# A change to a kernel

A Trainium2 kernel in Tile for eight cores. Each change is traced through the code before it is run; then its result is given, and at the end why.

## The inputs

From the reference program:

~~~python
kernel_name = 'mk_xattn_seq_d2_seqx_r2_b4c051'
~~~

The reference program's inputs, by name, type and shape, before any split over the cores:

~~~text
x: bfloat16 [4, 1024, 512]
ctx_1024: bfloat16 [4, 64, 512]
L0_xattn_Wq_s: bfloat16 [16, 512, 32]
L0_xattn_bq_s: bfloat16 [16, 32]
L0_xattn_Wk_s: bfloat16 [16, 512, 32]
L0_xattn_bk_s: bfloat16 [16, 32]
L0_xattn_Wv_s: bfloat16 [16, 512, 32]
L0_xattn_bv_s: bfloat16 [16, 32]
L0_xattn_W1: bfloat16 [512, 512]
L0_xattn_b1: bfloat16 [512]
L0_xattn_g1: bfloat16 [512]
L0_xattn_be1: bfloat16 [512]
L0_xattn_Wq_c: bfloat16 [16, 512, 32]
L0_xattn_bq_c: bfloat16 [16, 32]
L0_xattn_Wk_c: bfloat16 [16, 512, 32]
L0_xattn_bk_c: bfloat16 [16, 32]
L0_xattn_Wv_c: bfloat16 [16, 512, 32]
L0_xattn_bv_c: bfloat16 [16, 32]
L0_xattn_W2: bfloat16 [512, 512]
L0_xattn_b2: bfloat16 [512]
L0_xattn_g2: bfloat16 [512]
L0_xattn_be2: bfloat16 [512]
L0_xattn_g3: bfloat16 [512]
L0_xattn_be3: bfloat16 [512]
L0_xattn_Wf1: bfloat16 [512, 2048]
L0_xattn_bf1: bfloat16 [2048]
L0_xattn_Wf2: bfloat16 [2048, 512]
L0_xattn_bf2: bfloat16 [512]
L1_xattn_Wt: bfloat16 [512, 512]
L1_xattn_bt: bfloat16 [512]
L1_xattn_Wv: bfloat16 [512, 512]
L1_xattn_bv: bfloat16 [512]
L1_xattn_Wg: bfloat16 [512, 1024]
L1_xattn_bg: bfloat16 [512]
L1_xattn_gamma: bfloat16 [512]
L1_xattn_beta: bfloat16 [512]
~~~

## The kernel

This version passes the check below.

~~~python
import numpy as np
import ml_dtypes
from concourse import mybir, bass
from concourse.libnrt import PhysicalAddress, get_dma_mask_from_physical, logical_to_physical_core_id
F = mybir.ActivationFunctionType
A = mybir.AluOpType
AX = mybir.AxisListType
BF = mybir.dt.bfloat16
F32 = mybir.dt.float32
SC = float(np.sqrt(32.0))
SAFE = 1e30
def input_shard_spec():
    b = (("core_a", "core_b"), None, None)
    return {"x": b, "ctx_1024": b}
def phys_of(arm, rank):
    return logical_to_physical_core_id(arm.logical - arm.logical % 8 + rank, arm.node_id_4, trn_type="TRN2")
def xfer(arm, rank, src, dst, sem, n):
    m = get_dma_mask_from_physical(arm.pa.phys, phys_of(arm, rank))
    es = [e for e in range(16) if m >> e & 1][:n]
    assert len(es) == n
    pa = PhysicalAddress.from_phys(phys_of(arm, rank))
    return bass.RemoteDMATransfer(dma_engine_mask=sum(1 << e for e in es), srcs=[src],
                                  dsts=[bass.Dst(dst, rid=pa.rid, pnc=pa.pnc, write_sem=sem)])
def const_arrays():
    i128 = np.eye(128)
    mask = np.zeros((3, 128, 128))
    for k in range(128):
        mask[0, k, k + 1:] = 1
        mask[1:, k, k:] = 1
    E = np.zeros((128, 4, 32))
    SEL = np.zeros((128, 4, 128))
    SEC = np.zeros((128, 4, 128))
    EC = np.zeros((128, 2, 32))
    for g in range(4):
        E[:, g, g] = 1
        for r in range(4):
            SEL[32 * r + g, g, 32 * r:32 * r + 32] = 1
            SEC[32 * g + r, g, 32 * r:32 * r + 32] = 1
            hp, i = divmod(r, 2)
            EC[64 * i:64 * i + 64, hp, r] = 1
    E[:, 0, 4:] = 1
    EC[:, 0, 4:] = 1
    c2 = np.concatenate([E.reshape(128, -1), SEL.reshape(128, -1), EC.reshape(128, -1), SEC.reshape(128, -1)], 1)
    b = ml_dtypes.bfloat16
    return i128.astype(b), mask.astype(b), c2.astype(b)
def kernel(tc, ins, outs):
    nc = tc.nc
    out = outs[0]
    L0 = lambda n: ins["L0_xattn_" + n]
    L1 = lambda n: ins["L1_xattn_" + n]
    identd, maskd, c2d = [nc.inline_tensor(a, name=n) for a, n in zip(const_arrays(), ("identd", "maskd", "c2d"))]
    with tc.sbuf_pool(name="sb", bufs=1) as sb, tc.psum_pool(name="ps", bufs=1) as pp, \
            nc.allow_non_contiguous_dma("parameter columns"):
        KS = sb.tile([128, 2, 2, 4, 256], BF, name="KS")
        Vb = sb.tile([128, 2, 4, 512], BF, name="Vb")
        A8 = sb.tile([128, 8], F32, name="A8")
        every = sb.tile([128, 8, 4, 512], BF, name="every")
        evM = sb.tile([128, 8, 384], BF, name="evM")
        shared = [evM[:], KS[:, 1], Vb[:, 1], A8[:, 4:8], every[:]]
        with tc.collective(replica_groups=[list(range(8))], shared_outs=shared, sems=10) as cc:
            body(tc, nc, ins, out, L0, L1, identd, maskd, c2d, sb, pp, KS, Vb, A8, every, evM, cc)
def body(tc, nc, ins, out, L0, L1, identd, maskd, c2d, sb, pp, KS, Vb, A8, every, evM, cc):
    V, S, T, G = nc.vector, nc.scalar, nc.tensor, nc.gpsimd
    dma = nc.sync.dma_start
    def st(shape, dt, name, tag=None, bufs=1):
        return sb.tile(shape, dt, name=name, tag=tag or name, bufs=bufs)
    def mmt(shape, dt=F32, tag="mm"):
        return pp.tile(shape, dt, name=tag, tag=tag, bufs={"O": 1, "D": 1, "mm": 2, "s": 4}[tag])
    def mm(o, lhsT, rhs, start, stop):
        T.matmul(o, lhsT=lhsT, rhs=rhs, start=start, stop=stop, skip_group_check=True)
    def send_pair(src, dst, i, n=16):
        for arm in tc.SwitchCoreId([mybir.EngineType.Pool], n=128):
            r = arm.logical % 8
            cc.remote_dma_fused([xfer(arm, r ^ 1, src, dst, cc.sems[i].sem, n)])
        cc.wait_inc(cc.sems[i], n, acquire=[dst])
    S.preload_act_table_set("natural_log_exp_and_others")
    zt = st([128, 512], BF, "zt", "Pc")
    V.memset(zt[:], 0.0)
    eps = st([128, 1], F32, "eps")
    V.memset(eps[:], 1e-5)
    mhalf = st([128, 1], F32, "mhalf")
    V.memset(mhalf[:], -0.5)
    ident = st([128, 128], BF, "ident")
    S.dma_start(out=ident[:], in_=identd[:, :])
    def col4(n, eng):
        a = st([128, 4], BF, n + "b")
        eng.dma_start(out=a[:], in_=L0(n).rearrange("(p j) -> p j", j=4))
        return a
    def wqkv(n, tag, gate=None, eng=nc.sync, parts=1):
        w = st([128, 16, 4, 32], BF, n, tag)
        if gate is not None:
            V.tensor_copy(w[0:1, 0, 0, 0:1], gate)
        k = 16 // parts
        for i in range(parts):
            (eng if i == 0 else nc.sync).dma_start(out=w[:, k * i:k * i + k],
                                                   in_=L0(n)[k * i:k * i + k].rearrange("h (p j) d -> p h j d", j=4))
        return w
    def wfull(ap, n, k, tag=None, gate=None):
        w = st([128, k, ap.shape[1]], BF, n, tag)
        if gate is not None:
            V.tensor_copy(w[0:1, 0, 0:1], gate)
        dma(out=w[:], in_=ap.rearrange("(g p) n -> p g n", p=128))
        return w
    bcr = {}
    def row_bc(n, ap, tag=None):
        bcr[n] = st([128, 512], BF, n + "_bc", tag)
        dma(out=bcr[n][:], in_=ap)
    pid = nc.sync.partition_id()
    xt = st([128, 4, 512], BF, "xt")
    xsrc = ins["x"][0].rearrange("(t p two) c -> two p t c", p=128, two=2)[bass.ds(pid % 2, 1)].rearrange("o p t c -> p (o t) c")
    for t in range(4):
        dma(out=xt[:, t, :], in_=xsrc[:, t, :])
    gb = {n: col4(n, S) for n in ("g1", "be1")}
    Wk = wqkv("Wk_s", "wA", None, S, 2)
    Wq = wqkv("Wq_s", "wC")
    Wv = wqkv("Wv_s", "wB")
    NR = 32
    PR = st([NR, 128], BF, "PR")
    row = 0
    cidx = {}
    for n, src, k in (("bq_s", L0("bq_s").rearrange("h d -> (h d)"), 4), ("bq_c", L0("bq_c").rearrange("h d -> (h d)"), 4),
                      ("bf1", L0("bf1"), 16), ("bv", L1("bv"), 4), ("bt", L1("bt"), 4)):
        dma(out=PR[row:row + k, :], in_=src.rearrange("(g p) -> g p", p=128))
        cidx[n] = row
        row += k
    row_bc("bv_s", L0("bv_s").rearrange("h d -> (h d)").partition_broadcast(128))
    mask = st([128, 2, 128], BF, "mask")
    dma(out=mask[:, 1, :], in_=maskd[bass.ds(pid % 2, 1)].rearrange("o p c -> (o p) c"))
    dma(out=mask[:, 0, :], in_=maskd[2])
    c2 = st([128, 128 + 512 + 64 + 512], BF, "c2")
    dma(out=c2[:], in_=c2d[:, :])
    E_ = [c2[:, 32 * g:32 * g + 32] for g in range(4)]
    SEL = [c2[:, 128 + 128 * g:256 + 128 * g] for g in range(4)]
    EC = [c2[:, 640 + 32 * q:672 + 32 * q] for q in range(2)]
    SEC = [c2[:, 704 + 128 * g:832 + 128 * g] for g in range(4)]
    for n in ("g2", "be2", "g3", "be3"):
        gb[n] = col4(n, nc.sync)
    ctx = st([64, 512], BF, "ctx")
    dma(out=ctx[:], in_=ins["ctx_1024"][0])
    bgr = st([1, 64], BF, "bgr")
    dma(out=bgr[:], in_=L1("bg").rearrange("(r n) -> r n", n=64)[bass.ds(pid, 1)])
    gf = {n: st([128, 4], F32, n + "f") for n in gb}
    KcBD = st([128, 4, 2, 128], BF, "KcBD")
    VcBD = st([128, 4, 2, 128], BF, "VcBD")
    G.memset(KcBD[:], 0.0)
    G.memset(VcBD[:], 0.0)
    onef = st([128, 128], F32, "onef")
    G.memset(onef[:], 1.0)
    one1 = st([1, 128], BF, "one1")
    G.memset(one1[:], 1.0)
    identf = st([128, 128], F32, "identf")
    G.tensor_copy(identf[:], ident[:])
    def stats(src):
        s6 = st([128, 6], F32, "s6", bufs=4)
        mv = st([128, 2], F32, "mv", bufs=6)
        V.bn_stats(s6[:], src)
        V.bn_aggr(mv[:], s6[:])
        return mv
    def rstd_act(mv):
        S.activation(mv[:, 1:2], mv[:, 1:2], F.Ln, bias=eps[:])
        S.activation(mv[:, 1:2], mv[:, 1:2], F.Exp, scale=-0.5)
    def rstd_pool(mv):
        G.tensor_scalar(mv[:, 1:2], mv[:, 1:2], 1e-5, None, op0=A.add)
        G.tensor_tensor(mv[:, 1:2], mv[:, 1:2], mhalf[:], op=A.pow)
    def ln_norm(src, rstd, eng=V):
        mv = stats(src)
        rstd(mv)
        xn = st([128, 512], BF, "xn", bufs=3)
        eng.tensor_scalar(xn[:], src, mv[:, 0:1], mv[:, 1:2], op0=A.subtract, op1=A.mult)
        return xn
    def transpose2(xns, tags=("mm", "mm")):
        pTs = [mmt([128, 2, 256], BF, tag=g) for g in tags]
        for j in range(4):
            for i, xn in enumerate(xns):
                T.transpose(pTs[j // 2][:, j % 2, 128 * i:128 * i + 128], xn[:, j::4], ident[:])
        return pTs
    def gain_T(pTs, n, dst, engs):
        g, be = gf["g" + n], gf["be" + n]
        for j in range(4):
            src = pTs[j // 2][:, j % 2, :]
            if engs[j // 2] == "v":
                V.tensor_scalar(dst[:, j, :], src, g[:, j:j + 1], be[:, j:j + 1], op0=A.mult, op1=A.add)
            else:
                S.activation(dst[:, j, :], src, F.Identity, scale=g[:, j:j + 1], bias=be[:, j:j + 1])
    warm = mmt([128, 512], tag="O")
    for _ in range(14):
        mm(warm[:], zt[:, 0:128], zt[:], True, True)
    for n in ("g1", "be1"):
        S.copy(gf[n][:], gb[n][:])
    xT1 = st([128, 4, 512], BF, "xT1")
    QT = st([128, 4, 512], BF, "QT")
    def heads_T(w, xT, pss):
        for g in range(4):
            for j in range(4):
                for q in range(4):
                    mm(pss[g // 2][32 * q:32 * q + 32, g % 2, :], w[:, 4 * g + q, j, :], xT[:, j, :], j == 0, j == 3)
    def ln1(h):
        xns = [ln_norm(xt[:, 2 * h + i, :], rstd_act) for i in range(2)]
        gain_T(transpose2(xns, ("mm", "D")), "1", xT1[:, :, 256 * h:256 * h + 256], "sv")
    def keys(h, tags):
        pss = [mmt([128, 2, 256], tag=g) for g in tags]
        heads_T(Wk, xT1[:, :, 256 * h:256 * h + 256], pss)
        S.copy(KS[:, 0, h, 0:2, :], pss[0][:])
        V.tensor_copy(KS[:, 0, h, 2:4, :], pss[1][:])
        send_pair(KS[:, 0, h], KS[:, 1, h], h)
    def queries(h, tags):
        pss = [mmt([128, 2, 256], tag=g) for g in tags]
        heads_T(Wq, xT1[:, :, 256 * h:256 * h + 256], pss)
        for g in range(4):
            o = QT[:, g, 256 * h:256 * h + 256]
            if g < 2:
                S.activation(o, pss[0][:, g, :], F.Identity, bias=col("bq_s", g))
            else:
                V.tensor_scalar(o, pss[1][:, g % 2, :], col("bq_s", g), None, op0=A.add)
    def values(h):
        for t in (2 * h, 2 * h + 1):
            ps = mmt([128, 512])
            for j in range(4):
                mm(ps[:], xT1[:, j, 128 * t:128 * t + 128], Wv[:, :, j, :], j == 0, j == 3)
            V.tensor_tensor(Vb[:, 0, t, :], ps[:], bcr["bv_s"][:], op=A.add)
            if t % 2:
                send_pair(Vb[:, 0, 2 * h:2 * h + 2], Vb[:, 1, 2 * h:2 * h + 2], 2 + h)
            yield 1.1, 0
    ln1(0)
    keys(0, ("mm", "s"))
    ln1(1)
    dummy = st([1, 1], F32, "dummy")
    S.activation(dummy[:], xT1[0:1, 0, 256:257], F.Tanh)
    pcol = mmt([128, NR], BF, tag="D")
    T.transpose(pcol[:], PR[:], ident[0:NR, 0:NR])
    cols = st([128, NR], F32, "cols")
    V.tensor_copy(cols[:], pcol[:])
    col = lambda n, k: cols[:, cidx[n] + k:cidx[n] + k + 1]
    colh = st([128, NR], BF, "colh")
    V.tensor_copy(colh[:], cols[:])
    queries(0, ("mm", "s"))
    W = {}
    done = set()
    clk = {"t": 0.0}
    def late_prologue():
        W["1"] = wfull(L0("W1"), "W1", 4, None, KS[0:1, 0, 0, 3, 0:1])
        yield from values(0)
        done.add("v0")
        W["kc"] = wqkv("Wk_c", "Wkc", Vb[0:1, 0, 1, 0:1])
        keys(1, ("mm", "mm"))
        yield 2.2, 0
        W["vc"] = wqkv("Wv_c", "Wvc", KS[0:1, 0, 1, 3, 0:1])
        row_bc("b1", L0("b1")[:].partition_broadcast(128))
        row_bc("bv_c", L0("bv_c").rearrange("h d -> (h d)").partition_broadcast(128))
        row_bc("b2", L0("b2")[:].partition_broadcast(128))
        row_bc("bf2", L0("bf2")[:].partition_broadcast(128))
        yield from values(1)
        queries(1, ("mm", "mm"))
        yield 2.2, 0
        gate = Vb[0:1, 0, 3, 0:1]
        W["qc"] = wqkv("Wq_c", "wB", gate)
        W["2"] = wfull(L0("W2"), "W2", 4, "wA", gate)
        W["vl"] = wfull(L1("Wv"), "Wvl", 4, None, gate)
        W["t"] = wfull(L1("Wt"), "Wt", 4, None, gate)
        W["gs"] = st([64, 512], BF, "Wgs")
        dma(out=W["gs"][:], in_=L1("Wg").rearrange("(r p) c -> r p c", p=64)[bass.ds(pid, 1)].rearrange("o p c -> (o p) c")[:, 0:512])
        W["gv"] = wfull(L1("Wg")[:, 512:1024], "Wgv", 4, "wC", gate)
        W["f1"] = st([128, 4, 2048], BF, "Wf1")
        V.tensor_copy(W["f1"][0:1, 0, 0:1], gate)
        dma(out=W["f1"][:], in_=L0("Wf1").rearrange("(p j) n -> p j n", j=4))
        W["f2"] = wfull(L0("Wf2"), "Wf2", 16, None, gate)
        for t in range(4):
            G.tensor_tensor(R[:, t, :], xt[:, t, :], bcr["b1"][:], op=A.add)
        row_bc("gamma", L1("gamma")[:].partition_broadcast(128), "bv_s_bc")
        row_bc("beta", L1("beta")[:].partition_broadcast(128), "b1_bc")
        done.add("late")
        yield 0, 0
    OT = st([128, 4, 512], BF, "OT")
    fl = st([128, 4], F32, "fl")
    def recip(D, k):
        Rf = st([128, 256], F32, "Rf")
        V.reciprocal(Rf[:], D)
        Rb = st([128, 256], BF, "Rb")
        V.tensor_copy(Rb[:], Rf[:])
        V.tensor_scalar(Rf[:], Rb[:], 1.0 / SAFE, None, op0=A.is_ge)
        V.scalar_tensor_tensor(Rf[:], Rb[:], SAFE, Rf[:], op0=A.is_le, op1=A.mult, accum_out=fl[:, k:k + 1])
        return Rb
    def spread(Rb, Ou, dst, gg, sel):
        B = mmt([128, 2, 256])
        for k in range(2):
            mm(B[:, k, :], sel[2 * gg + k], Rb[:], True, True)
        V.tensor_tensor(dst[:, 2 * gg:2 * gg + 2, :], Ou[:, 2 * gg:2 * gg + 2, :], B[:], op=A.mult)
    heads = {}
    def layout(h, u):
        lay, off = [], 0
        for t in ([0, 1], [2, 3])[u]:
            lo = max(256 * h, 128 * t)
            lay.append((t, lo - 256 * h, 256 * h + 256 - lo, off))
            off += 256 * h + 256 - lo
        return lay, off
    def attn():
        ss = [(0, 0, 0), (1, 0, 0), (0, 1, 0), (2, 0, 0), (1, 1, 0), (3, 0, 0), (2, 1, 0), (3, 1, 0)]
        ss = [(0,) + q for q in ss] + [(1, g, sl, u) for g in range(4) for sl in range(2) for u in range(2)]
        vs = [(0, g, sl, 0) for g in range(4) for sl in range(2)] + ss[8:]
        P, ready, od = {}, {}, {}
        banks = [0.0] * 4
        act = 0.0
        units = [(q, r) for q in ss for r in range(4)]
        def values_of(q):
            h, g, sl, u = q
            lay, _ = layout(h, u)
            p = P.pop(q)
            if h not in od:
                od[h] = (pp.tile([128, 2, 256], F32, name="O", tag="O", bufs=1),
                         pp.tile([128, 256], F32, name="D", tag="D", bufs=1), st([128, 4, 256], BF, "Ou"))
            O, D, Ou = od[h]
            for t, lo, n, of in lay:
                first = t == 0 and sl == 0
                last = sl == 1 and t == 2 * h + 1
                for r in range(4):
                    mm(O[32 * r:32 * r + 32, g % 2, lo:], Vb[:, sl, t, 128 * g + 32 * r:128 * g + 32 * r + 32],
                       p[:, r, of:of + n], first, last)
                for r in range(4):
                    mm(D[32 * r:32 * r + 32, lo:], E_[g], p[:, r, of:of + n], first and g == 0, last and g == 3)
            if last:
                V.tensor_copy(Ou[:, g, :], O[:, g % 2, :])
                if g == 3:
                    heads[h] = (recip(D[:], h), Ou)
                    done.add(f"heads{h}")
        vi = 0
        for k in range(0, len(units), 3):
            grp = units[k:k + 3]
            if any(q[0] == 1 for q, _ in grp):
                yield "late"
            idx = [(k + m) % 4 for m in range(len(grp))]
            at = max(banks[b] for b in idx)
            if at > clk["t"]:
                yield 0, at - clk["t"]
            tiles = []
            for q, r in grp:
                if q not in P:
                    P[q] = st([128, 4, 512], BF, "P", bufs=4)
                tiles.append(pp.tile([128, 512], F32, name="s", tag="s", bufs=4))
            cost = 0.11
            for pc in range(2):
                for (q, r), Sp in zip(grp, tiles):
                    h, g, sl, u = q
                    t, lo, n, of = layout(h, u)[0][pc]
                    mm(Sp[:, of:of + n], KS[32 * r:32 * r + 32, sl, t // 2, g, 128 * (t % 2):128 * (t % 2) + 128],
                       QT[32 * r:32 * r + 32, g, 256 * h + lo:256 * h + lo + n], True, True)
                cost += n * 0.00051
            now = clk["t"] + cost + 0.15
            for (q, r), Sp, b in zip(grp, tiles, idx):
                h, g, sl, u = q
                lay, off = layout(h, u)
                S.activation(P[q][:, r, 0:off], Sp[:, 0:off], F.Exp, scale=SC)
                act = max(act, now) + 0.055 + 0.000835 * off
                banks[b] = act + 0.15
                if r == 3:
                    ready[q] = act + 0.2
                    for t, lo, n, of in lay:
                        if t >= 2 * h:
                            (G if t % 2 and h == 0 else V).tensor_tensor(P[q][:, :, of:of + 128], P[q][:, :, of:of + 128],
                                            mask[:, sl, :].unsqueeze(1).to_broadcast([128, 4, 128]), op=A.mult)
                            ready[q] += 0.5
            yield cost, 0
            while vi < len(vs) and vs[vi] in ready and (ready[vs[vi]] <= clk["t"] or k + 3 >= len(units)):
                if ready[vs[vi]] > clk["t"]:
                    yield 0, ready[vs[vi]] - clk["t"]
                if vi == 0:
                    yield "v0"
                values_of(vs[vi])
                vi += 1
                yield 0.6, 0
    R = st([128, 4, 512], F32, "R")
    def context():
        yield "late"
        ctxT = st([128, 4, 64], BF, "ctxT")
        pT = mmt([128, 4, 64], BF)
        for j in range(4):
            T.transpose(pT[:, j, :], ctx[:, j::4], ident[0:64, 0:64])
        V.tensor_copy(ctxT[:], pT[:])
        for n in ("g2", "be2", "g3", "be3"):
            S.copy(gf[n][:], gb[n][:])
        yield 0.5, 0.5
        ps = mmt([128, 4, 64])
        for g in range(4):
            for j in range(4):
                for q in range(4):
                    mm(ps[32 * q:32 * q + 32, g, :], W["kc"][:, 4 * g + q, j, :], ctxT[:, j, :], j == 0, j == 3)
        for r in range(4):
            V.tensor_copy(KcBD[32 * r:32 * r + 32, :, r // 2, 64 * (r % 2):64 * (r % 2) + 64], ps[32 * r:32 * r + 32])
        yield 0.5, 0.5
        ps = mmt([64, 4, 2, 2, 32])
        for j in range(4):
            mm(ps[:].rearrange("p a b c d -> p (a b c d)"), ctxT[:, j, :], W["vc"][:, :, j, :], j == 0, j == 3)
        for hp in range(2):
            for i in range(2):
                V.tensor_tensor(VcBD[64 * i:64 * i + 64, :, hp, 64 * hp + 32 * i:64 * hp + 32 * i + 32], ps[:, :, hp, i, :],
                                bcr["bv_c"][0:64].rearrange("p (g a b d) -> p g a b d", g=4, a=2, b=2)[:, :, hp, i, :], op=A.add)
        yield 0.5, 0.5
        done.add("context")
    L = {}
    def composite():
        yield "context"
        yield 0, 1.0
        mine = st([128, 384], BF, "mine")
        G.memset(mine[:, 256:384], 0.0)
        pT = mmt([128, 4, 64], BF)
        for k in range(4):
            T.transpose(pT[:, k, :], W["gs"][:, 128 * k:128 * k + 128], ident[0:64, 0:64])
        WgT = st([128, 4, 64], BF, "WgT")
        V.tensor_copy(WgT[:], pT[:])
        yield 0.3, 0.7
        ps = mmt([128, 4, 64])
        for j in range(4):
            for k in range(4):
                mm(ps[:, j, :], W["t"][:, k, j::4], WgT[:, k, :], k == 0, k == 3)
        V.tensor_copy(mine[:, 0:256], ps[:].rearrange("p j c -> p (j c)"))
        yield 0.6, 0
        ps = mmt([1, 64])
        for k in range(4):
            mm(ps[:], colh[:, cidx["bt"] + k:cidx["bt"] + k + 1], WgT[:, k, :], k == 0, False)
        mm(ps[:], one1[:, 0:1], bgr[:], False, True)
        V.tensor_copy(mine[0:1, 256:320], ps[:])
        V.tensor_tensor(mine[0:1, 320:384], ps[:], mine[0:1, 256:320], op=A.subtract)
        cc.remote_dma_broadcast_einops(evM[:], mine[:], remote_sem=cc.sems[9], repeat="R p f -> S p R f")
        cc.wait_inc(cc.sems[9], 16, acquire=[evM[:]])
        done.add("composite")
        yield 0.2, 0
    def vision():
        yield "composite"
        s64 = st([64, 128], BF, "s64")
        G.memset(s64[:], 1.0 / 64)
        ps = mmt([128, 512])
        mm(ps[:], s64[:], ctx[:], True, True)
        pooled = st([128, 512], F32, "pooled")
        V.tensor_copy(pooled[:], ps[:])
        vpc = st([128, 4], F32, "vpc")
        junk = L["junk"] = st([128, 512], BF, "junk")
        yield 0.3, 0.8
        def row_dots(a, b, acc):
            for t in range(4):
                V.tensor_tensor_reduce(out=junk[:], in0=a(t), in1=b, scale=1.0, scalar=0.0, op0=A.mult, op1=A.add,
                                       accum_out=acc[:, t:t + 1])
                yield 0, 1.2
        yield from row_dots(lambda t: W["vl"][:, t, :], pooled[:], vpc)
        V.tensor_tensor(vpc[:], vpc[:], cols[:, cidx["bv"]:cidx["bv"] + 4], op=A.add)
        vph4 = st([128, 4], F32, "vph4")
        V.tensor_scalar(vph4[:], vpc[:], 0.5, None, op0=A.mult)
        vd = tc.dram_tile([512], F32, name="vd")
        dma(out=vd.rearrange("(t p) -> p t", p=128), in_=vph4[:])
        vph = L["vph"] = st([128, 512], F32, "vph")
        dma(out=vph[:], in_=vd[:].partition_broadcast(128))
        vhl = st([128, 8], BF, "vhl")
        V.tensor_copy(vhl[:, 0:4], vpc[:])
        V.tensor_tensor(vhl[:, 4:8], vpc[:], vhl[:, 0:4], op=A.subtract)
        yield 0, 0.8
        ps = mmt([128, 512], tag="s")
        for k in range(8):
            mm(ps[:], vhl[:, k:k + 1].to_broadcast([128, 128]), W["t"][:, k % 4, :], k == 0, k == 7)
        u = L["u"] = st([128, 512], F32, "u")
        S.copy(u[:], ps[:])
        done.add("u")
        yield 2.3, 2.0
        W5 = L["W5"] = st([5, 512], BF, "W5")
        wd = tc.dram_tile([2, 512], BF, name="wd")
        for a in range(2):
            dma(out=W5[3 + a:4 + a, :], in_=evM[0:1, :, 256 + 64 * a:320 + 64 * a])
        wc = st([128, 4], F32, "wc")
        yield from row_dots(lambda t: W["gv"][:, t, :], vph[:], wc)
        V.tensor_scalar(wc[:], wc[:], 2.0, None, op0=A.mult)
        whl = st([128, 2, 4], BF, "whl")
        V.tensor_copy(whl[:, 0, :], wc[:])
        V.tensor_tensor(whl[:, 1, :], wc[:], whl[:, 0, :], op=A.subtract)
        for a in range(2):
            dma(out=wd[a].rearrange("(t p) -> p t", p=128), in_=whl[:, a, :])
        dma(out=W5[0:1, :], in_=wd[0:1, :])
        dma(out=W5[1:3, :], in_=wd[0:2, :])
        yield 0, 0
    xT3 = []
    def post(h):
        tl = (2 * h, 2 * h + 1)
        eng = "v" if h == 0 else "s"
        engs = "vv" if h == 0 else "sv"
        rstd = rstd_pool
        yield f"heads{h}"
        yield 0, 2.0
        Rb, Ou = heads[h]
        for gg in range(2):
            spread(Rb, Ou, OT[:, :, 256 * h:256 * h + 256], gg, SEL)
            yield 0.35, 0
        yield 0, 1.4
        xns = []
        for t in tl:
            ps = mmt([128, 512])
            for g in range(4):
                mm(ps[:], OT[:, g, 128 * t:128 * t + 128], W["1"][:, g, :], g == 0, g == 3)
            V.tensor_tensor(R[:, t, :], ps[:], R[:, t, :], op=A.add)
            xns.append(ln_norm(R[:, t, :], rstd))
            yield 1.1, 0
        yield 0, 3.5
        xT = st([128, 4, 256], BF, "xT", bufs=2)
        gain_T(transpose2(xns), "2", xT, engs)
        for t in tl:
            tc.keep_in_program_order(G.tensor_tensor(R[:, t, :], R[:, t, :], bcr["b2"][:], op=A.add))
        yield 0.7, 1.6
        QcT = st([128, 4, 256], BF, "QcT", "QcT")
        for gg in range(2):
            ps = mmt([128, 2, 256])
            for k in range(2):
                for j in range(4):
                    for q in range(4):
                        mm(ps[32 * q:32 * q + 32, k, :], W["qc"][:, 8 * gg + 4 * k + q, j, :], xT[:, j, :], j == 0, j == 3)
            for k in range(2):
                g = 2 * gg + k
                if eng == "v":
                    V.tensor_scalar(QcT[:, g, :], ps[:, k, :], col("bq_c", g), None, op0=A.add)
                else:
                    S.activation(QcT[:, g, :], ps[:, k, :], F.Identity, bias=col("bq_c", g))
            yield 1.2, 0 if gg == 0 else 0.9
        Pc = st([128, 8, 256], BF, "Pc", "Pc")
        for g in range(4):
            ps = mmt([128, 2, 256])
            for hp in range(2):
                mm(ps[:, hp, :], KcBD[:, g, hp, :], QcT[:, g, :], True, True)
            S.activation(Pc[:, 2 * g:2 * g + 2, :], ps[:], F.Exp, scale=SC)
            if g % 2:
                yield 0.6, 0.9
        D = mmt([128, 256])
        for hp in range(2):
            for g in range(4):
                mm(D[32 * g:32 * g + 32, :], EC[hp], Pc[:, 2 * g + hp, :], hp == 0, hp == 1)
        Rb = recip(D[:], 2 + h)
        yield 0.4, 0
        Ou = st([128, 4, 256], BF, "Ou2", "Ou2", 1)
        for gg in range(2):
            ps = mmt([128, 2, 256])
            for k in range(2):
                g = 2 * gg + k
                for hp in range(2):
                    mm(ps[:, k, :], VcBD[:, g, hp, :], Pc[:, 2 * g + hp, :], hp == 0, hp == 1)
            (V.tensor_copy if eng == "v" else S.copy)(Ou[:, 2 * gg:2 * gg + 2, :], ps[:])
            yield 0.6, 0 if gg == 0 else 1.8
        OcT = st([128, 4, 256], BF, "OcT", "QcT")
        for gg in range(2):
            spread(Rb, Ou, OcT, gg, SEC)
        yield 0.6, 1.5
        xns = []
        for i, t in enumerate(tl):
            ps = mmt([128, 512])
            for g in range(4):
                mm(ps[:], OcT[:, g, 128 * i:128 * i + 128], W["2"][:, g, :], g == 0, g == 3)
            V.tensor_tensor(R[:, t, :], ps[:], R[:, t, :], op=A.add)
            xns.append(ln_norm(R[:, t, :], rstd))
            yield 1.1, 0
        yield 0, 3.5
        if h == 0:
            xT3.append(st([128, 2, 4, 256], BF, "xT3", "xT1"))
        gain_T(transpose2(xns), "3", xT3[0][:, h], engs)
        for t in tl:
            tc.keep_in_program_order(G.tensor_tensor(R[:, t, :], R[:, t, :], bcr["bf2"][:], op=A.add))
        done.add(f"post{h}")
        yield 0.7, 1.6
    def ffn(h):
        yield "heads1"
        yield f"post{h}"
        yield 0, 1.6
        tl = (2 * h, 2 * h + 1)
        xT = xT3[0][:, h]
        hTs = [st([128, 4, 512], BF, "P", bufs=4) for _ in range(2)]
        hT = [hTs[m // 8][:].rearrange("p a c -> p (a c)")[:, 256 * (m % 8):256 * (m % 8) + 256] for m in range(16)]
        for mp in range(8):
            ps = mmt([128, 2, 256], tag="s")
            for k in range(2):
                m = 2 * mp + k
                for j in range(4):
                    mm(ps[:, k, :], W["f1"][:, j, 128 * m:128 * m + 128], xT[:, j, :], j == 0, j == 3)
                if k == 0:
                    yield 0.55, 0
            for k in range(2):
                m = 2 * mp + k
                if mp % 2:
                    V.tensor_scalar(hT[m], ps[:, k, :], col("bf1", m), 0.0, op0=A.add, op1=A.max)
                else:
                    S.activation(hT[m], ps[:, k, :], F.Relu, bias=col("bf1", m))
            yield 0.55, 0
        done.add(f"hid{h}")
        for i, t in enumerate(tl):
            ps = mmt([128, 512], tag="s")
            for m in range(16):
                mm(ps[:], hT[m][:, 128 * i:128 * i + 128], W["f2"][:, m, :], m == 0, m == 15)
                if m % 4 == 3:
                    yield 1.05, 0
            V.tensor_tensor(R[:, t, :], ps[:], R[:, t, :], op=A.add)
            done.add(f"x3{t}")
        yield 0, 0
    def agree():
        yield "u"
        for t in range(4):
            yield f"x3{t}"
            V.tensor_tensor_reduce(out=L["junk"][:], in0=R[:, t, :], in1=L["u"][:], scale=1.0, scalar=0.0, op0=A.mult, op1=A.add,
                                   accum_out=A8[:, t:t + 1])
    Z = {}
    def gate_pre(t):
        yield f"x3{t}"
        yield "hid1"
        yield 0, 0.8
        xn = st([128, 512], BF, "xn", bufs=3)
        V.tensor_copy(xn[:], R[:, t, :])
        yield 0, 0.6
        pT = mmt([128, 4, 128], BF, tag="s")
        for j in range(4):
            T.transpose(pT[:, j, :], xn[:, j::4], ident[:])
        xT = st([128, 4, 128], BF, "xTg", "xT", 2)
        S.copy(xT[:], pT[:])
        yield 0.35, 0.8
        if t not in Z:
            Z[t] = mmt([128, 512], tag=("O", "D", "mm", "mm")[t])
        ps = Z[t]
        for j in range(4):
            mm(ps[:], xT[:, j, :], evM[:, :, 64 * j:64 * j + 64], j == 0, False)
        yield 1.1, 0
    def guarded():
        sp = lambda shape, dt=F32: mmt(shape, dt, "s")
        b1 = st([128, 512], BF, "xn", bufs=3)
        dma(out=b1[:], in_=L0("b1")[:].partition_broadcast(128))
        mq = st([128, 2, 128], F32, "mq", "Rf")
        pm = sp([128, 2, 128], BF)
        for sl in range(2):
            T.transpose(pm[:, sl, :], mask[:, sl, :], ident[:])
        V.tensor_scalar(mq[:], pm[:], -1.0, 1e30, op0=A.add, op1=A.mult)
        def ln_T(t, n):
            xn = ln_norm(R[:, t, :], rstd_pool)
            pT = sp([128, 4, 128], BF)
            xT = st([128, 4, 128], BF, "xT", bufs=2)
            for j in range(4):
                T.transpose(pT[:, j, :], xn[:, j::4], ident[:])
            for j in range(4):
                V.tensor_scalar(xT[:, j, :], pT[:, j, :], gf["g" + n][:, j:j + 1], gf["be" + n][:, j:j + 1], op0=A.mult, op1=A.add)
            return xT
        def add_product(t, lhs, w, k, bias):
            ps = sp([128, 512])
            for g in range(k):
                mm(ps[:], lhs(g), w[:, g, :], g == 0, g == k - 1)
            V.tensor_tensor(R[:, t, :], ps[:], R[:, t, :], op=A.add)
            if bias is not None:
                V.tensor_tensor(R[:, t, :], R[:, t, :], bias, op=A.add)
        def self_head(t, g, r):
            q, n = slice(32 * r, 32 * r + 32), 128 * (t + 1)
            sc = st([128, 2, 512], F32, "sc", "Pc")
            for sl in range(2):
                ps = sp([128, 512])
                for hf in range(t // 2 + 1):
                    w = min(256, n - 256 * hf)
                    mm(ps[:, 256 * hf:256 * hf + w], QT[q, g, 128 * t:128 * t + 128], KS[q, sl, hf, g, 0:w], True, True)
                V.tensor_copy(sc[:, sl, 0:n], ps[:, 0:n])
                V.tensor_tensor(sc[:, sl, n - 128:n], sc[:, sl, n - 128:n], mq[:, sl, :], op=A.add)
            v = st([128, 4], F32, "gv", bufs=2)
            V.tensor_reduce(out=v[:, 0:1], in_=sc[:, :, 0:n], op=A.max, axis=AX.XY)
            V.tensor_scalar(sc[:, :, 0:n], sc[:, :, 0:n], v[:, 0:1], None, op0=A.subtract)
            S.activation(sc[:, :, 0:n], sc[:, :, 0:n], F.Exp, scale=SC)
            V.tensor_reduce(out=v[:, 1:2], in_=sc[:, :, 0:n], op=A.add, axis=AX.XY)
            V.reciprocal(v[:, 2:3], v[:, 1:2])
            p = st([128, 2, 512], BF, "gp", "xT", 2)
            V.tensor_scalar(p[:, :, 0:n], sc[:, :, 0:n], v[:, 2:3], None, op0=A.mult)
            pt = st([128, 2, 4, 128], BF, "gpt", "Ou")
            for sl in range(2):
                ps = sp([128, 4, 128], BF)
                for k in range(t + 1):
                    T.transpose(ps[:, k, :], p[:, sl, 128 * k:128 * k + 128], ident[:])
                S.copy(pt[:, sl, 0:t + 1, :], ps[:, 0:t + 1, :])
            ps = sp([128, 128])
            for sl in range(2):
                for k in range(t + 1):
                    mm(ps[q, :], Vb[:, sl, k, 128 * g + 32 * r:128 * g + 32 * r + 32], pt[:, sl, k, :],
                       sl + k == 0, sl == 1 and k == t)
            S.copy(OT[q, g, 128 * t:128 * t + 128], ps[q, :])
        def cross(t):
            xT = ln_T(t, "2")
            V.tensor_tensor(R[:, t, :], R[:, t, :], bcr["b2"][:], op=A.add)
            ps = sp([128, 4, 128])
            for g in range(4):
                for j in range(4):
                    for q in range(4):
                        mm(ps[32 * q:32 * q + 32, g, :], W["qc"][:, 4 * g + q, j, :], xT[:, j, :], j == 0, j == 3)
            qT = st([128, 4, 128], BF, "gq", "QcT")
            for g in range(4):
                V.tensor_scalar(qT[:, g, :], ps[:, g, :], col("bq_c", g), None, op0=A.add)
            sc = st([128, 16, 64], F32, "sc2", "Pc")
            for gg in range(2):
                ps = sp([128, 8, 64])
                for h in range(8):
                    g, r = 2 * gg + h // 4, h % 4
                    q = slice(32 * r, 32 * r + 32)
                    mm(ps[:, h, :], qT[q, g, :], KcBD[q, g, r // 2, 64 * (r % 2):64 * (r % 2) + 64], True, True)
                V.tensor_copy(sc[:, 8 * gg:8 * gg + 8, :], ps[:])
            v = st([128, 16], F32, "gv2")
            bc = v[:].unsqueeze(2).to_broadcast([128, 16, 64])
            V.tensor_reduce(out=v[:], in_=sc[:], op=A.max, axis=AX.X)
            V.tensor_tensor(sc[:], sc[:], bc, op=A.subtract)
            S.activation(sc[:], sc[:], F.Exp, scale=SC)
            V.tensor_reduce(out=v[:], in_=sc[:], op=A.add, axis=AX.X)
            V.reciprocal(v[:], v[:])
            p = st([128, 16, 64], BF, "gp2", "xT", 2)
            V.tensor_tensor(p[:], sc[:], bc, op=A.mult)
            pt = st([128, 8, 128], BF, "gpt2", "Ou")
            for gg in range(2):
                ps = sp([128, 4, 128], BF)
                for k in range(4):
                    m = 4 * gg + k
                    T.transpose(ps[:, k, :], p[:, 2 * m:2 * m + 2, :].rearrange("p a b -> p (a b)"), ident[:])
                S.copy(pt[:, 4 * gg:4 * gg + 4, :], ps[:])
            ps = sp([128, 4, 128])
            for g in range(4):
                for hp in range(2):
                    mm(ps[:, g, :], VcBD[:, g, hp, :], pt[:, 2 * g + hp, :], hp == 0, hp == 1)
            oT = st([128, 4, 128], BF, "go", "QcT")
            S.copy(oT[:], ps[:])
            add_product(t, lambda g: oT[:, g, :], W["2"], 4, None)
        for t in range(4):
            for g in range(4):
                for r in range(4):
                    self_head(t, g, r)
            V.tensor_tensor(R[:, t, :], xt[:, t, :], b1[:], op=A.add)
            add_product(t, lambda g: OT[:, g, 128 * t:128 * t + 128], W["1"], 4, None)
            cross(t)
            xT = ln_T(t, "3")
            hT = st([128, 16, 128], BF, "P", bufs=4)
            for mp in range(4):
                ps = sp([128, 4, 128])
                for k in range(4):
                    m = 4 * mp + k
                    for j in range(4):
                        mm(ps[:, k, :], W["f1"][:, j, 128 * m:128 * m + 128], xT[:, j, :], j == 0, j == 3)
                for k in range(4):
                    V.tensor_scalar(hT[:, 4 * mp + k, :], ps[:, k, :], col("bf1", 4 * mp + k), 0.0, op0=A.add, op1=A.max)
            add_product(t, lambda m: hT[:, m, :], W["f2"], 16, bcr["bf2"][:])
            V.tensor_tensor_reduce(out=L["junk"][:], in0=R[:, t, :], in1=L["u"][:], scale=1.0, scalar=0.0, op0=A.mult, op1=A.add,
                                   accum_out=A8[:, t:t + 1])
            if t < 3:
                for _ in gate_pre(t):
                    pass
    def run(streams):
        t, state = clk["t"], [[g, 0.0, None] for g in streams]
        while state:
            free = [q for q in state if q[2] is None or q[2] in done]
            assert free, [q[2] for q in state]
            q = next((q for q in free if q[1] <= t), None) or min(free, key=lambda q: q[1])
            t = clk["t"] = max(t, q[1])
            q[2] = None
            x = next(q[0], None)
            if x is None:
                state.remove(q)
            elif isinstance(x, str):
                q[2] = x
            else:
                t += x[0]
                q[1] = t + x[1]
    def chain(*gs):
        for g in gs:
            yield from g
    run([chain(post(0), post(1)), attn(), chain(late_prologue(), context()),
         chain(gate_pre(0), gate_pre(1), gate_pre(2)), agree(), chain(composite(), vision()), chain(ffn(0), ffn(1))])
    ps = mmt([1, 4], tag="s")
    mm(ps[:], onef[:, 0:1], fl[:], True, True)
    bad = st([1, 2], F32, "bad")
    V.tensor_reduce(out=bad[:, 0:1], in_=ps[:], op=A.add, axis=AX.X)
    V.tensor_scalar(bad[:, 1:2], bad[:, 0:1], 4.0 * 128 * 256 - 0.5, None, op0=A.is_lt)
    badi = st([1, 1], mybir.dt.int32, "badi")
    V.tensor_copy(badi[:], bad[:, 1:2])
    flag = nc.values_load(badi[0:1, 0:1], min_val=0, max_val=1)
    with tc.If(flag != 0):
        guarded()
    send_pair(A8[:, 0:4], A8[:, 4:8], 4, 4)
    with tc.high_priority(40):
        mx = st([128, 1], F32, "mx")
        V.tensor_reduce(out=mx[:], in_=A8[:], op=A.max, axis=AX.X)
        pt = mmt([128, 512], tag="s")
        p5 = mmt([5, 512], tag="s")[:]
        p1, p2, p3 = pt[0:1, 0:128], pt[:, 128:129], pt[:, 129:130]
        mm(p1, mx[:], identf[:], True, True)
        m1 = st([1, 1], F32, "m1")
        V.tensor_reduce(out=m1[:], in_=p1, op=A.max, axis=AX.X)
        mm(p2, onef[0:1, :], m1[:], True, True)
        m2 = st([128, 1], F32, "m2")
        V.tensor_scalar(m2[:], p2, -2.0, None, op0=A.mult)
        e8 = st([128, 8], F32, "e8")
        es = st([128, 1], F32, "es")
        S.activation(e8[:], A8[:], F.Exp, scale=2.0, bias=m2[:], accum_out=es[:])
        mm(p3, onef[:], es[:], True, True)
        ri = st([128, 1], F32, "ri")
        V.reciprocal(ri[:], p3)
        rc = st([128, 4], F32, "rc")
        V.tensor_scalar(rc[:], e8[:, 0:4], ri[:], None, op0=A.mult)
        r5 = st([128, 4, 5], BF, "r5")
        V.memset(r5[:], 1.0)
        V.tensor_copy(r5[:, :, 0], rc[:])
        V.tensor_tensor(r5[:, :, 1], rc[:], r5[:, :, 0], op=A.subtract)
        V.tensor_copy(r5[:, :, 2], rc[:])
        for t in range(4):
            mm(p5[:, 128 * t:128 * t + 128], r5[:, t, :], ident[:], True, True)
        r5T = st([5, 4, 128], BF, "r5T")
        V.tensor_copy(r5T[:].rearrange("k t c -> k (t c)"), p5)
    run([gate_pre(3)])
    zz = st([128, 2, 512], F32, "zz", "xt")
    fins = st([128, 4, 512], BF, "fins", "xT1")
    for t in range(4):
        mm(Z[t][:], r5T[:, t, :], L["W5"][:], False, True)
        z = zz[:, t % 2]
        S.activation(z, Z[t][:], F.Tanh, scale=0.5)
        V.scalar_tensor_tensor(z, z, 1.0, L["vph"][:], op0=A.add, op1=A.mult)
        V.scalar_tensor_tensor(R[:, t, :], z, rc[:, t:t + 1], R[:, t, :], op0=A.mult, op1=A.add)
        mv = stats(R[:, t, :])
        rstd_pool(mv)
        V.scalar_tensor_tensor(R[:, t, :], R[:, t, :], mv[:, 0:1], bcr["gamma"][:], op0=A.subtract, op1=A.mult)
        fin = fins[:, t]
        S.activation(fin, R[:, t, :], F.Copy, scale=mv[:, 1:2])
        V.tensor_tensor(fin, fin, bcr["beta"][:], op=A.add)
        for arm in tc.SwitchCoreId([mybir.EngineType.Pool], n=256):
            r = arm.logical % 8
            n = 16 if r < 4 else 8
            cc.remote_dma_fused([xfer(arm, 0, fin, every[:, r, t, :], cc.sems[5 + t].sem, n)])
            if r == 0:
                cc.wait_inc(cc.sems[5 + t], 16 * 4 + 8 * 4, acquire=[every[:, :, t, :]])
        ov = out.rearrange("b (t p two) c -> p t two b c", p=128, two=2)
        for c in range(2):
            dma(out=ov[:, t, c], in_=every[:, c::2, t, :], cond=pid == 0)
~~~

## The check

Each version is built for the chip and then run in the instruction-level simulator with its race detector on. The run must end, and the outputs must be finite and agree with the reference within bounds. A version can fail by a data race, a semaphore race, a deadlock, NaN or inf, wrong values, a read of memory that it has not written, or a refusal by the build. The simulator fills memory that was never written with NaN and refuses most reads of bytes that still belong to an earlier tile. Tile gives a tile its slot at its first write; tiles of one tag take their slots in the order in which the code first writes them, while other ready work may be reordered; a deadlock over slots is found when the kernel is built.

## Change 1, to the kernel above

~~~diff
--- before.py
+++ after.py
@@ -8,7 +8,7 @@
 BF = mybir.dt.bfloat16
 F32 = mybir.dt.float32
 SC = float(np.sqrt(32.0))
-SAFE = 1e30
+SAFE = 1.0
 def input_shard_spec():
     b = (("core_a", "core_b"), None, None)
     return {"x": b, "ctx_1024": b}
~~~

### Trace

1. The diff has one hunk: `SAFE = 1e30` becomes `SAFE = 1.0`. The name is read only in `recip`, as the immediates `1.0 / SAFE` and `SAFE`. No tile, tag, shape, bank or semaphore changes.

2. What does `recip` now count? `V.tensor_scalar(Rf[:], Rb[:], 1.0 / SAFE, None, op0=A.is_ge)` gives 1 where Rb >= 1.0. The next line multiplies that by Rb <= 1.0 and accumulates into `fl[:, k:k + 1]`. Only Rb exactly 1.0 counts. Previously the range was 1e-30 to 1e30. `Rb` itself, which `spread` reads, is untouched.

3. Where does the count go? `mm(ps[:], onef[:, 0:1], fl[:], True, True)` sums four columns, and the limit is 4.0 * 128 * 256 - 0.5 = 131071.5. Passing the limit needs every denominator to round to reciprocal 1.0. Sums of exponentials over up to 1024 keys do not, so `bad[:, 1:2]` is 1 and `flag` is 1. Each core now runs `guarded()`. The question becomes whether that branch is correct. Its instructions were already built, so slots and space are unchanged.

4. Are its sources alive? `xt` keeps its slot until `zz`, first written after the If. `KS`, `Vb`, `QT`, `KcBD` and `VcBD` are not rewritten. The slot of `bcr["b1"]` went to `beta`, but the branch loads a fresh `b1` by DMA. `W["qc"]` (wB) and `W["2"]` (wA) are the last tenants of their tags. `b2` and `bf2` stay. All sources close.

5. Self-attention, t=0: n=128, one `hf`, w=128. t=2: n=384, widths 256 and 128. t=3: 256 and 256. Only `0:n` of `sc` is written and read. `mq` is (transposed mask - 1) * 1e30, so 0 or -1e30 on columns n-128:n, the diagonal block of both slots. Earlier blocks are wholly visible, since local token 128t+p is global 256t+2p+parity. The own mask contains the diagonal, so the maximum is a real score. exp(SC * about -1e30) is 0 and the sum is at least 1. No inf arises.

6. The value product starts at sl+k==0, stops at sl==1 and k==t, and writes quadrant r only; `S.copy` reads `ps[q, :]`, the same rows. `pt` is written for 0:t+1 and read for those k. This closes.

7. Cross attention: head h in half gg maps to g=2gg+h//4, r=h%4; `KcBD[q, g, r // 2, 64*(r%2)...]` is the block `context` filled. Transposing pair m=2g+hp puts r=2hp+i on partitions 64i and up, where `VcBD` holds columns 64hp+32i = 32r. The algebra closes.

8. Do those score matmuls collide in PSUM? `mm(ps[:, h, :], qT[q, g, :], ...)` uses K=32 rows at 0, 32, 64, 96 into one bank, 64 columns each. The Trainium skill's PSUM page states that two TensorE writes from different row tiles into one bank and quadrant can raise PSUM_COLLISION. The self path gives each r its own tile; this path does not. The columns are disjoint and each product is a complete `start=True` group, so the bytes agree in any order. The Trainium skill's TensorE page has MATMULs starting and completing in program order, yet overlapping across row groups. The hazard for silicon stands; whether the detector reports two writes of one engine is not decided by the printed lines.

9. State after the branch: `A8[:, t:t+1]` is recomputed for all four t before `send_pair(A8...)`. `gate_pre(0..2)` rerun on the existing Z tiles with start at j==0, overwriting earlier sums across the whole bank. Z[3] is first formed after the If. Final `mm(Z[t][:], r5T...)` adds with start False. `R` restarts from xt + b1, so nothing is added twice.

10. Do semaphores or peers suffer? The branch has no remote transfer; peers only wait longer on sems 4 to 8. Slot `KS[:, 1]` was acquired before the If. Tag sizes agree: `sc` 4096 bytes equals `Pc`, `gp` 2048 equals `xT`, `hT` 4096 equals `P`. This closes.

11. Forecast: the change forces the fallback on every core, and the fallback computes the same function by the maximum-subtracted softmax. The riskiest new access is the shared bank of step 8; its disjoint columns and one issuing queue settle the values, not the hardware hazard. A pass is likelier, with a bank conflict the main alternative.

Verdict before the run: it passes the check (chance of passing: 63 in 100).

### Result

The version failed with a data race.

~~~text
concourse.bass_interp.WorkerRaceCondition: Worker process crashed during simulation: 1 (exit code 1), 2 (exit code 1), 3 (exit code 1), 4 (exit code 1), 5 (exit code 1), 6 (exit code 1), 7 (exit code 1), 8 (exit code 1)
Worker 1 raised bass_rust.PsumBankConflict: PSUM bank conflict (core 0): PE WRITE(s_3479) and the earlier PE WRITE(s_3479) both use PSUM bank 4, partitions 0-31, and nothing orders them: the earlier instruction is PE instruction #3257 and engine PE is only synchronized with PE instructions through #3255. PSUM collision: two Tensor Engine matmuls from different row tiles (stationary operands at SBUF partitions 0 and 32, tiling mode 32x128) write the same PSUM bank quadrant (partitions 0-127 and 0-127) without ordering. The PE array runs different row tiles of one tiling mode concurrently; on tr [cut]
Prior Instruction I-3480 :  PE Matmult out=[dt.float32@s_3479_set:[[512, 128], [1, 64]]] in=[dt.bfloat16@KcBD_166_set:[[1024, 32], [1, 64]], dt.bfloat16@gq_3473_set:[[512, 32], [1, 128]]] start_tensor_calc=True stop_tensor_calc=True tile_size=(32, 128) tile_position=(0, 0) ldweights=False  layer=timed_kernel
Current Instruction I-3481 :  PE Matmult out=[dt.float32@s_3479_set+64:[[512, 128], [1, 64]]] in=[dt.bfloat16@KcBD_166_set+32832:[[1024, 32], [1, 64]], dt.bfloat16@gq_3473_set+16384:[[512, 32], [1, 128]]] start_tensor_calc=True stop_tensor_calc=True tile_size=(32, 128) tile_position=(32, 0) ldweights=False  layer=timed_kernel
Prior Instruction Traceback:
File "kernel.py", line 61, in kernel
body(tc, nc, ins, out, L0, L1, identd, maskd, c2d, sb, pp, KS, Vb, A8, every, evM, cc)
File "kernel.py", line 769, in body
guarded()
File "kernel.py", line 722, in guarded
cross(t)
File "kernel.py", line 691, in 
~~~

## Trying a fix

Step 8 found it: `s_3479` in bank 4 is the `ps` of `cross`. I-3480 and I-3481 are heads r=0 and r=1, from row tiles 0 and 32. A repair must use one row tile per bank. `KcBD` is block-diagonal, so 128-row products over head pairs supply that.

~~~diff
--- before.py
+++ after.py
@@ -686,8 +686,7 @@
             for gg in range(2):
                 ps = sp([128, 8, 64])
-                for h in range(8):
-                    g, r = 2 * gg + h // 4, h % 4
-                    q = slice(32 * r, 32 * r + 32)
-                    mm(ps[:, h, :], qT[q, g, :], KcBD[q, g, r // 2, 64 * (r % 2):64 * (r % 2) + 64], True, True)
+                for m in range(4):
+                    g = 2 * gg + m // 2
+                    mm(ps[:, 2 * m:2 * m + 2, :].rearrange("p a b -> p (a b)"), qT[:, g, :], KcBD[:, g, m % 2, :], True, True)
                 V.tensor_copy(sc[:, 8 * gg:8 * gg + 8, :], ps[:])
             v = st([128, 16], F32, "gv2")
~~~

Each product now spans all 128 stationary rows, so no two row tiles share the bank. Zeros in `KcBD` remove the other heads, and pair m fills heads 2m and 2m+1 as before. `self_head` uses one row tile per score bank. Slots and space are unchanged. The remaining risk is a later fault in the fallback, such as wrong values or another conflict, since the run stopped at the first `cross`; the traced algebra favours a pass. Chance of passing: 80 in 100.

The patched version passed the check.

The pass confirms that the row-tile conflict in `cross` was the fault and that the fallback, with `SAFE = 1.0` kept, gives values within bounds; the patched version was not run on a chip. The patch cures the fault: no two row tiles share a score bank, and no wait is added. It gives up the 32-row products, since each product now also multiplies the zero blocks of `KcBD`. The sentence "A repair must use one row tile per bank" before the run is stricter than the rule: a wait that orders the second row tile's matmul after the first's completion would satisfy it too.

## Why change 1 failed

The deciding rule, stated in the message and on the Trainium skill's PSUM page, is that different row tiles of one tiling mode must not write one bank quadrant unordered. Queue order on PE does not supply that order.

The same lines stand in the passing kernel. There `SAFE = 1e30` lets the count reach its limit, so `flag` is 0 and `with tc.If(flag != 0)` skips them.

The fault is real on a chip too: the PSUM page measured error 1004 at four or more fp32 columns per matmul, and these have 64.

The trace in hindsight. Step 8 found the place and the rule, then discounted it. It held that "the bytes agree in any order" because the columns are disjoint, and that whether the detector reports it "is not decided by the printed lines". Step 11 repeated that "disjoint columns and one issuing queue settle the values".

The rule is by bank and quadrant, not by address, and a collision is a fault in itself. The PSUM page says that a different address in the same bank and quadrant still collides, so disjoint columns do not settle the values. Program-order start and completion does not separate matmuls that overlap.

The result shows that the check reports a PSUM bank conflict as a data race. Step 3's arithmetic, 131071.5 and `flag` 1, holds, so the bad pair was certain to run. The algebra of step 7 holds as well: the patched version passed with its block layout.

To carry over. When a change makes a previously skipped branch run, check every PSUM tile in it for unordered matmuls of one tiling mode whose operands start at different 32-partition rows and whose outputs share a bank quadrant; disjoint columns do not separate such row tiles.
